# A change to a kernel

A Trainium2 kernel in raw Bass. Each change is traced through the code before it is run; then its result is given, and at the end why.

## The kernel

This version passes the check below. Parts that the changes do not touch are left out, as marked.

~~~python
from contextlib import ExitStack
import concourse.bass as bass
from concourse import mybir
F32 = mybir.dt.float32
F32R = mybir.dt.float32r
U32 = mybir.dt.uint32
I32 = mybir.dt.int32
BF16 = mybir.dt.bfloat16
ALU = mybir.AluOpType
ACT = mybir.ActivationFunctionType
AXX = mybir.AxisListType.X
P = 128
# ... lines 13 to 18 left out
ATTENTION_WIDTH = 1024
EXPERT_WIDTH = 128
BATCH_TOKENS = 256
BATCH_TILES = BATCH_TOKENS // P
# ... lines 23 to 25 left out
GROUP_START = [sum(GROUP_BATCHES[:g]) for g in range(GROUPS + 1)]
EARLY = GROUP_START[-1] - 1
SET_BATCHES = 2
SET_TILES = SET_BATCHES * BATCH_TILES
# ... lines 30 to 51 left out
def split_products(eng, out, left, right, first=True, last=True):
    eng.matmul(out, left[0], right[0], start=first, stop=False)
    eng.matmul(out, left[0], right[1], start=False, stop=False)
    return eng.matmul(out, left[1], right[0], start=False, stop=last)
class Shared:
    def __init__(self, ctx, nc, B, S, D, n_exp):
        def sb(name, shape, dt=F32):
            return ctx.enter_context(nc.sbuf_tensor(name, shape, dt))
        def sem(name):
            return ctx.enter_context(nc.semaphore(name))
        self.ident = sb("ident", [P, P])
        self.gate = sb("gate", [P, D // P, n_exp])
        self.gate_b = sb("gate_b", [P, n_exp])
        self.iota = sb("iota", [P, n_exp])
        self.rows = Ring(sb, sem, "rows", 3, [P, S // P, D], F32)
# ... lines 67 to 76 left out
        wv_at = -(-nc.sbuf_base // 32) * 32
        self.wv = [sb("wv" + part, [P, D // P, ATTENTION_WIDTH], F32R) for part in ("_hi", "_lo")]
        at = -(-nc.sbuf_base // 32) * 32
        self.wqk = [sb(n, [P, D // P, ATTENTION_WIDTH], F32R) for n in ("wq_hi", "wq_lo", "wk_hi", "wk_lo")]
        self.s_weights = [sem(f"s_weights{i}") for i in range(N_EXPERTS)]
        block = 4 * TOPK * D
        self.blocks = [nc.alloc_sbuf_tensor_at(f"block{n}", [P, TOPK * D], F32, offset=at + n * block)[:, :]
                       for n in range(len(self.wqk) * D // P * ATTENTION_WIDTH // (TOPK * D))]
        h1 = 2 * EXPERT_WIDTH
        spare = [nc.alloc_sbuf_tensor_at(f"spare{n}", [P, D // P, ATTENTION_WIDTH], F32, offset=wv_at + n * 4 * D // P * ATTENTION_WIDTH)
# ... lines 87 to 92 stand in the diff
        self.s_rows_out = [sem(f"s_rows_out{i}") for i in range(4)]
        self.s_zero = [sem(f"s_zero{g}") for g in range(GROUPS)]
        self.sorted_rows = [nc.dram_tensor(f"sorted_rows{g}", [2 * PAIRS_OF[g] * P, D], F32, kind="Internal").ap()
                            for g in range(GROUPS)]
        self.xn_rows = nc.dram_tensor("xn_rows", [EARLY, S, D], F32, kind="Internal").ap()
        self.router = Router(ctx, nc, self)
    def raw_weights(self, e):
        first, second = self.raw[e % len(self.raw)]
        return first.rearrange("p (k n) -> p k n", n=2 * EXPERT_WIDTH), second
    def load_weights(self, sp, e, w13T, w2T):
        first, second = self.raw_weights(e)
        sp.dma_start(first, w13T[e].rearrange("(k p) n -> p k n", p=P)).then_inc(self.s_weights[e], DMA)
        sp.dma_start(second, w2T[e]).then_inc(self.s_weights[e], DMA)
    def weights_here(self, eng, e):
        eng.wait_ge(self.s_weights[e], 3 * DMA)
# ... lines 108 to 111 left out
class Router:
    def __init__(self, ctx, nc, shared):
        def sb(what, shape, dt=F32):
            return ctx.enter_context(nc.sbuf_tensor("r_" + what, shape, dt))
        def sem(what):
            return ctx.enter_context(nc.semaphore("r_" + what))
        self.shared = shared
# ... lines 119 to 132 left out
        self.before = sb("before", [P, N_EXPERTS])
# ... lines 134 to 154 left out
    def choose(self, dve, s, k):
# ... lines 156 to 165 left out
        elif k == 2:
            self.chain(dve.tensor_tensor(self.bi[:, :, :], sc[:, :, :],
                                         self.shared.gate_b[:, :].unsqueeze(1).broadcast_to([P, SET_TILES, N_EXPERTS]), ALU.add))
        elif k in (3, 4):
# ... lines 170 to 172 left out
        elif k in (5, 6):
# ... lines 174 to 176 left out
        elif k == 7:
            self.chain(dve.tensor_copy(self.topf[:, :, :], self.topi[:, :, 0:TOPK]))
        elif k == 8:
# ... lines 180 to 182 left out
        elif k == 9:
            self.chain(dve.tensor_tensor(self.halves[:, :, :, :], onehot[:, :, 0:2, :], onehot[:, :, 2:4, :], ALU.add))
        elif k == 10:
            dve.tensor_tensor(self.mask[:, at, :], self.halves[:, :, 0, :], self.halves[:, :, 1, :], ALU.add).then_inc(
                self.s_mask, 1)
        elif k == 11:
            self.chain(dve.tensor_tensor(self.prod[:, :, :, :], onehot,
                                         sc[:, :, :].unsqueeze(2).broadcast_to([P, SET_TILES, TOPK, N_EXPERTS]), ALU.mult))
            self.chain_here(dve)
            self.chain(dve.reduce_sum(self.taken[:, :, :], self.prod[:, :, :, :], AXX))
        elif k == 12:
            self.chain(dve.reduce_sum(self.wsum[:, :], self.taken[:, :, :], AXX))
        elif k == 13:
            self.chain(dve.reciprocal(self.wrec[:, :], self.wsum[:, :]))
        else:
            dve.scalar_tensor_tensor(self.shared.weight[:, SET_TILES * s:SET_TILES * (s + 1), :], self.taken[:, :, :], ROUTE_SCALE,
                                     self.wrec[:, :].unsqueeze(2).broadcast_to([P, SET_TILES, TOPK]), ALU.mult,
                                     ALU.mult).then_inc(self.s_weight, 1)
# ... lines 201 to 219 left out
    PLACE_STEPS = 8
# ... lines 221 to 224 left out
    def place(self, dve, g, k):
# ... lines 226 to 234 left out
        elif k < 5:
# ... lines 236 to 239 left out
        elif k == 5:
# ... lines 241 to 243 left out
        elif k == 6:
# ... lines 245 to 248 left out
        elif k == 7:
            self.chain(dve.tensor_tensor(self.pos[:, 0:n, :], self.pos[:, 0:n, :],
                                         self.before[:, :].unsqueeze(1).broadcast_to([P, n, N_EXPERTS]), ALU.add))
        else:
            first = (k - self.PLACE_STEPS) * SET_TILES
            end = min(first + SET_TILES, n)
            at = REGION_START[g]
            prod = self.prod[:, 0:end - first, :, :]
            self.chain(dve.tensor_tensor(prod, self.onehot[:, at + first:at + end, :, :],
                                         self.pos[:, first:end, :].unsqueeze(2).broadcast_to([P, end - first, TOPK, N_EXPERTS]),
                                         ALU.mult))
            self.chain_here(dve)
            self.chain(dve.reduce_sum(self.places[:, first:end, :], prod, AXX))
    def row_of_place(self, dve, g, k):
# ... lines 263 to 267 left out
        if k == 0:
# ... lines 269 to 272 left out
            self.chain(dve.scalar_tensor_tensor(row, tile, -1.0, at, ALU.mult, ALU.add))
        elif k == 1:
# ... lines 275 to 278 left out
            self.chain(dve.scalar_tensor_tensor(row, row, float(QUAD_TILES), quad, ALU.mult, ALU.add))
        else:
            self.chain(dve.scalar_tensor_tensor(quad, quad, -1.0, tile, ALU.mult, ALU.add))
            self.chain_here(dve)
            first = GROUP_START[g] * BATCH_TILES
            dve.scalar_tensor_tensor(self.shared.slot[:, first:first + n, :].rearrange("p t j -> p (t j)"), quad, 1.0 / P, row,
                                     ALU.mult, ALU.add).then_inc(self.s_slot, 1)
def attention_phase(nc, shared, *operands):
    shared.attention_operands = operands
def emit_attention(nc, shared, ident_dram, gate_wT, gate_b, iota, x, ctxT, mask, wqT, wkT, wvT, woT, x2, w13_sT, w2_sT, w13T, w2T):
    B, S, D = x.shape
# ... lines 290 to 292 left out
    NT = S // P
    NK = D // P
    NP = H // 2
    NE = INNER // P
    G = B * H
    EXP_LAG, T_LAG, PV_LAG, SUM_LAG = 1, 3, 4, 5
    E_RING, PT_RING, QK_RING = 5, 3, 3
# ... lines 300 to 321 left out
    shared.scattered_before = scattered
# ... lines 323 to 327 left out
    with ExitStack() as ctx:
        def sb(name, shape, dt=F32):
            return ctx.enter_context(nc.sbuf_tensor(name, shape, dt))
        def sem(name):
            return ctx.enter_context(nc.semaphore(name))
        def pair_of(name, shape):
            return sb(name + "_hi", shape, F32R), sb(name + "_lo", shape, F32R)
        assert INNER == ATTENTION_WIDTH
        wq, wk = shared.wqk[0:2], shared.wqk[2:4]
        wv = shared.wv
        wo = pair_of("wo", [P, NE, D])
# ... lines 339 to 341 left out
        chunks = [(slice_rows(w, k)[:, c:c + CW], [part[:, k, c:c + CW] for part in parts])
                  for w, parts in ((wkT, wk), (wqT, wq), (wvT, wv)) for k in range(NK) for c in range(0, INNER, CW)]
        EC = CW // D
        chunks += [(woT[c * P:(c + EC) * P, :].rearrange("(k p) n -> p k n", p=P), [part[:, c:c + EC, :] for part in wo])
                   for c in range(0, NE, EC)]
        W_K = NK * INNER // CW
        W_Q, W_V, W_O = 2 * W_K, 3 * W_K, len(chunks)
        ident = shared.ident
        x_in = Ring(sb, sem, "x_in", 4, [P, NT, D], F32)
        c_in = Ring(sb, sem, "c_in", 2, [P, NK, S], F32)
# ... lines 352 to 355 left out
        xnT = [pair_of(f"xnT{i}", [P, NK, S]) for i in range(2)]
        cT = [pair_of(f"cT{i}", [P, NK, S]) for i in range(2)]
        V = sb("V", [P, NT, NP, 4, DH], F32R)
        att = pair_of("att", [P, NE, S])
        att_sum = [sb(f"att_sum{i}", [P, S]) for i in range(2)]
        K_HI, Q_HI, K_LO, Q_LO = range(4)
# ... lines 362 to 366 left out
        PT = [pair_of(f"PT{i}", [P, NT, S]) for i in range(PT_RING)]
# ... lines 368 to 384 left out
        sv = Ring(sb, sem, "sv", 2, [P, NT, D], F32)
# ... lines 386 to 393 left out
        pT = [ctx.enter_context(nc.psum_tensor(f"pT{i}", [P, NT, S], F32)) for i in range(2)]
# ... lines 395 to 406 left out
        uses, number = {}, {}
# ... lines 408 to 410 left out
        FIRST = -1
# ... lines 412 to 437 left out
        def start_up(weight, part):
            first = uses[FIRST]
# ... lines 440 to 460 left out
        def _(sp):
# ... lines 462 to 477 left out
            def load_weights(i):
                if i in left_by:
                    first = left_by[i]
                    if first < W_V:
                        sp.wait_ge(s_wlo, first + 1)
                    else:
                        sp.wait_ge(s_olo, first - W_V + 1)
                sp.dma_start(staged(i), chunks[i][0]).then_inc(s_stage[i], DMA)
# ... lines 486 to 500 left out
            def clear_sorted(g, n):
# ... lines 502 to 505 left out
                sp.dma_start(to[n], zeros.unsqueeze(1).broadcast_to([DH, CLEAR_ROWS // DH, D])).then_inc(shared.s_zero[g], DMA)
# ... lines 507 to 517 left out
            sp.dma_start(ident[:, :], ident_dram).then_inc(shared.s_ident, DMA)
# ... lines 519 to 532 left out
            for g in steps:
# ... lines 534 to 548 left out
                if g == SHARED_STEP - 6:
# ... lines 550 to 553 left out
                    sp.wait_ge(s_pj, number[("xT", B - 1)] + 1)
# ... lines 555 to 570 left out
        def _(pool):
# ... lines 572 to 583 left out
            def split_context(b):
# ... lines 585 to 587 left out
                hi, lo = cT[b % 2]
                pool.tensor_copy(hi[:, :, :], c_in.tile(b)[:, :, :]).then_inc(s_chi, 1)
                pool.wait_ge(s_chi, b + 1)
                pool.tensor_tensor(lo[:, :, :], c_in.tile(b)[:, :, :], f32(hi[:, :, :]), ALU.subtract).then_inc(s_clo, 1)
# ... lines 592 to 605 left out
            def apply_norm2(b):
# ... lines 607 to 610 left out
                for t in range(NT):
                    pool.tensor_scalar(xn2[b % 2][:, t, :], x_in.tile(b)[:, t, :], mv2[:, t, 0:1], rstd2[:, t:t + 1],
                                       ALU.subtract, ALU.mult).then_inc(s_xn2, 1)
# ... lines 614 to 625 left out
            for g in range(G):
                b, h = divmod(g, H)
                if W_V + g < W_O:
                    hi, lo = chunks[W_V + g][1]
                    pool.wait_ge(s_whi, W_V + g + 1)
                    pool.tensor_tensor(lo, staged(W_V + g), f32(hi), ALU.subtract).then_inc(s_olo, 1)
# ... lines 632 to 653 left out
        def _(pe):
# ... lines 655 to 659 left out
            def fill(what):
# ... lines 661 to 695 left out
                elif kind == "q":
# ... lines 697 to 699 left out
                    pe.wait_ge(s_pjfree, number[("xT", b)] + 1)
# ... lines 701 to 713 left out
                else:
# ... lines 715 to 717 left out
                    first, end = half_at * NE // 2, (half_at + 1) * NE // 2
# ... lines 719 to 774 left out
        def _(act):
            def weight_hi(i):
                act.wait_ge(s_stage[i], DMA)
                act.activation(chunks[i][1][0], staged(i), ACT.Copy).then_inc(s_whi, 1)
            def hi_part(what):
# ... lines 780 to 799 left out
                else:
                    if n >= QK_RING:
                        act.wait_ge(s_S, 2 * (n - QK_RING + 1))
                    last = act.activation(qk_sp[qk_buf(n)][:, K_HI if kind == "k" else Q_HI, :], ps[:, 0:S], ACT.Copy)
                last.then_inc(s_hi, 1)
            start_up(weight_hi, hi_part)
            for g in steps:
# ... lines 807 to 819 left out
                if 0 <= n < G:
# ... lines 821 to 824 left out
                    act.activation(att_sum[pair % 2][half(a), :], pV[n % 2][half(1 - a), 0:S], ACT.Copy).then_inc(s_small, 1)
                todo = uses.get(g, ())
# ... lines 827 to 829 left out
                if 0 <= m < G:
# ... lines 831 to 833 left out
                    act.activation(PT[m % PT_RING][0][:, :, :], pT[m % 2][:, :, :], ACT.Copy).then_inc(s_pthi, 1)
                for what in todo[1:]:
                    hi_part(what)
                if 0 <= n < G and n % 2:
# ... lines 838 to 842 left out
                    act.activation(att[0][:, j, :], att_sum[pair % 2][:, :], ACT.Copy).then_inc(s_atthi, 1)
                if g == H:
                    act.wait_ge(shared.s_gate, 3 * DMA)
                    act.activation(gate[:, :, 0:N_EXPERTS], shared.gate[:, :, :], ACT.Copy).then_inc(s_gatehi, 1)
                if g == SHARED_STEP:
                    act.wait_ge(s_pj, number[("v", B - 1, 2 * NT - 1)] + 1)
                    act.wait_ge(shared.s_sw, 2 * DMA)
                    act.activation(shared.sw13[0][:, :, 0:2 * EXPERT_WIDTH], c_in.tiles[0][:, :, :], ACT.Copy)
                    act.activation(shared.sw13[0][:, :, 2 * EXPERT_WIDTH:], shared.gate[:, :, :], ACT.Copy)
                    act.activation(shared.sw2[0], c_in.tiles[1][:, 0, :], ACT.Copy).then_inc(shared.s_swhi, 1)
# ... lines 853 to 856 left out
            act.activation(shared.warm[:, :], shared.gate_b[:, 0:1], ACT.Silu)
        @block.vector
        def _(dve):
# ... lines 860 to 869 left out
            def apply_norm(b, t):
                if t == 0:
                    dve.wait_ge(s_rstd, b + 1)
                    if b:
                        dve.wait_ge(s_pj, number[("xT", b - 1)] + 1)
                dve.tensor_scalar(xn[:, t, :], x_in.tile(b)[:, t, :], mv[:, t, 0:1], rstd[:, t:t + 1],
                                  ALU.subtract, ALU.mult).then_inc(s_xn, 1)
# ... lines 877 to 886 left out
            def lo_part(what):
# ... lines 888 to 900 left out
                if kind == "wo":
# ... lines 902 to 906 left out
                    last = dve.tensor_tensor(xt, ps[:, 0:D], xt, ALU.add)
# ... lines 908 to 911 left out
                if kind == "rT":
                    hi, lo = xrT
                    last = dve.tensor_tensor(lo[:, :, :], ps[:, :].rearrange("p (k s) -> p k s", k=NK), f32(hi[:, :, :]), ALU.subtract)
                elif kind == "xT":
                    hi, lo = xnT[n % 2]
                    last = dve.tensor_tensor(lo[:, :, :], ps[:, :].rearrange("p (k s) -> p k s", k=NK), f32(hi[:, :, :]), ALU.subtract)
                elif kind == "v":
                    half_at, t = divmod(what[2], NT)
                    j = half_at * NP // 2
                    hi, lo = (V[:, t, j:j + NP // 2, at, :] for at in (slice(0, 4, 3), slice(1, 3)))
                    last = dve.tensor_tensor(lo, ps[:, :].rearrange("p (j a d) -> p j a d", a=2, d=DH), f32(hi), ALU.subtract)
                else:
                    plain = qk_sp[qk_buf(n)]
                    hi, lo = (K_HI, K_LO) if kind == "k" else (Q_HI, Q_LO)
                    last = dve.tensor_tensor(plain[:, lo, :], ps[:, 0:S], f32(plain[:, hi, :]), ALU.subtract)
# ... lines 927 to 933 left out
            def weight_lo(i):
                hi, lo = chunks[i][1]
                dve.wait_ge(s_whi, i + 1)
                dve.tensor_tensor(lo, staged(i), f32(hi), ALU.subtract).then_inc(s_wlo, 1)
# ... lines 938 to 943 left out
            for g in steps:
# ... lines 945 to 967 left out
                todo = uses.get(g, ())
                for what in todo[:1]:
                    lo_part(what)
                if 0 <= g - T_LAG < G:
                    n = g - T_LAG
                    dve.wait_ge(s_pthi, n + 1)
                    hi, lo = PT[n % PT_RING]
                    dve.tensor_tensor(lo[:, :, :], pT[n % 2][:, :, :], f32(hi[:, :, :]), ALU.subtract).then_inc(s_ptlo, 1)
# ... lines 976 to 995 left out
                if g == SHARED_STEP + 1:
                    dve.wait_ge(shared.s_swhi, 1)
                    for at, source in ((slice(0, 2 * EXPERT_WIDTH), c_in.tiles[0]), (slice(2 * EXPERT_WIDTH, None), shared.gate)):
# ... lines 999 to 1008 left out
def count_of(kind, units):
    return sum(u[0] == kind for u in units)
def expert_phase(nc, shared, x2, comb_dram, w13T, w2T, w13_sT, w2_sT, out):
    emit_attention(nc, shared, *shared.attention_operands, w13_sT, w2_sT, w13T, w2T)
    B, S, D = x2.shape
    N_EXP = w13T.shape[0]
    INTER = w2T.shape[1]
    NT, NK = S // P, D // P
    H1 = 2 * INTER
    LAST = B - 1
    router = shared.router
    assert B == GROUP_START[-1] and N_EXP == N_EXPERTS and S == BATCH_TOKENS and EARLY == LAST
    PARKED = [0, 1, 2, 3, 4, LAST]
    LATE_AT = PARKED.index(LAST)
    units = [("dense", b) for b in PARKED]
    units += [("sorted", g, k) for g in range(GROUPS) for k in range(PAIRS_OF[g])]
    first_c = [sum(PAIRS_OF[:g]) for g in range(GROUPS + 1)]
    sorted_end = [len(PARKED) + first_c[g + 1] for g in range(GROUPS)]
    COMBINE = 4
    TILE_STEPS, LANDED = 1.82, 6
    gather_of, at = [], 0.0
    gathers_at = {}
    for n in range(B * NT):
        g = sum(n >= start * NT for start in GROUP_START[1:GROUPS])
        at = max(at + TILE_STEPS, sorted_end[g] - 1 + LANDED)
        gather_of.append(int(at))
        for j in range(TOPK):
            gathers_at.setdefault(int(at + j * TILE_STEPS / TOPK), []).append((n, j))
    gather_at = {}
    for n, step in enumerate(gather_of):
        gather_at.setdefault(step, []).append(n)
# ... lines 1040 to 1042 left out
    while waiting or joined:
        i = len(units)
        if joined and gather_of[joined[0] * NT] <= i + 2:
            units.append(("dense", joined.pop(0)))
        elif waiting and gather_of[waiting[0] * NT + 1] + COMBINE + 4 <= i:
            units.append(("dense", waiting.pop(0)))
        else:
            units.append(("none",))
    assert count_of("dense", units) == B
    U = len(units)
    at_dense = {u[1]: i for i, u in enumerate(units) if u[0] == "dense"}
    at_sorted = {first_c[u[1]] + u[2]: i for i, u in enumerate(units) if u[0] == "sorted"}
    in_turn = [u[1] for u in units if u[0] == "dense"]
    turn_of = {b: m for m, b in enumerate(in_turn)}
    before_last = [b for b in in_turn if b != LAST]
    PARK, AFTER, SUM = "park", "after", "sum"
    uses = []
# ... lines 1060 to 1072 stand in the diff
    loads_at, stores_at = {}, {}
    for n, (load, store, kind, b) in enumerate(uses):
        loads_at.setdefault(load, []).append(n)
# ... lines 1076 to 1082 stand in the diff
    SET = SETS - 1
    LATE_GROUP = GROUPS - 1
    CHOOSE_AT = LATE_AT + 1
    RANKS_AT = CHOOSE_AT + 9
# ... lines 1087 to 1090 left out
    for b in range(scattered, B):
# ... lines 1092 to 1095 left out
        for n in range(NT * TOPK):
            scatter_at.setdefault(int(at + n * BATCH_STEPS / (NT * TOPK)), []).append((b, n // TOPK, n % TOPK))
    def is_a(kind, i):
        return 0 <= i < U and units[i][0] == kind
    def is_last(i):
        return is_a("dense", i) and units[i][1] == LAST
    def works(i):
        return 0 <= i < U and units[i][0] != "none"
    def worked(i):
        return sum(u[0] != "none" for u in units[:max(i, 0)])
    def sorted_number(i):
        return first_c[units[i][1]] + units[i][2]
# ... lines 1108 to 1111 left out
    with ExitStack() as ctx:
        def sb(name, shape, dt=F32):
            return ctx.enter_context(nc.sbuf_tensor(name, shape, dt))
        def sem(name):
            return ctx.enter_context(nc.semaphore(name))
        def pair_of(name, shape):
            return sb(name + "_hi", shape, F32R), sb(name + "_lo", shape, F32R)
        sorted_rows = shared.sorted_rows
        expert_rows = [nc.dram_tensor(f"expert_rows{g}", [2 * PAIRS_OF[g] * P, D], F32, kind="Internal").ap()
                       for g in range(GROUPS)]
        w13 = pair_of("w13", [P, N_EXP, NK, H1])
        w2 = pair_of("w2", [P, N_EXP, D])
        assert H1 == 2 * EXPERT_WIDTH
        sw13, sw2 = shared.sw13, shared.sw2
        x_ln = [shared.rows.tile(2), sb("x_ln3", [P, NT, D])] + [shared.rows.tile(n) for n in range(2)]
        NLN = len(x_ln)
        s_xln = [shared.s_first_rows] + [sem(f"e_xln{n}") for n in range(1, NLN)]
        xn_last = sb("xn_last", [P, NT, D])
        s_xlast = sem("e_xlast")
        s_toscat = [sem(f"e_toscat{n}") for n in range(2)]
        acc_ring = {SUM: range(0, SUM_TILES), PARK: range(SUM_TILES, NACC), AFTER: range(SUM_TILES, NACC)}
        acc_of, acc_turn, held = [], [], {}
        for load, store, kind, b in uses:
# ... lines 1135 to 1137 left out
            acc_of.append(ring.start + n % len(ring))
            acc_turn.append(n // len(ring))
            before = [u for u in range(len(acc_of) - 1) if acc_of[u] == acc_of[-1]]
            assert not before or load >= uses[before[-1]][1], (uses[before[-1]], load)
        blocks = shared.blocks
        acc = [blocks[7][:, n * NT * D:(n + 1) * NT * D].rearrange("p (t d) -> p t d", d=D) for n in range(2)]
        acc += [sb(f"acc{n}", [P, NT, D]) for n in range(2, NACC)]
        s_accin, s_accout = [sem(f"e_accin{n}") for n in range(NACC)], [sem(f"e_accout{n}") for n in range(NACC)]
# ... lines 1146 to 1153 stand in the diff
        s_yst = [sem(f"e_yst{n}") for n in range(NYS)]
        NCB = 4
        cbuf = [blocks[n].rearrange("p (j d) -> p j d", d=D) for n in range(NCB)]
        s_cg = [sem(f"e_cg{n}") for n in range(NCB)]
        x_last = xg[NXG - 1][:, 0:NT, :]
        to_scatter = [cbuf[n][:, 0:NT, :] for n in range(2)]
        HELD = len(shared.raw)
        st6, mv = sb("est", [P, NT, 6]), sb("emv", [P, NT, 2])
        veps, rstd, nmr = (sb(f"e{what}", [P, NT]) for what in ("veps", "rstd", "nmr"))
        mhalf = sb("emhalf", [P, NT])
        expert_of = sb("expert_of", [1, 2 * first_c[-1]], I32)
        pT = [ctx.enter_context(nc.psum_tensor(f"epT{n}", [P, NK, S], F32)) for n in range(2)]
        pG = [ctx.enter_context(nc.psum_tensor(f"epG{n}", [P, NT, H1], F32)) for n in range(2)]
        pH = ctx.enter_context(nc.psum_tensor("epH", [P, 512], F32))
        pY = [ctx.enter_context(nc.psum_tensor(f"epY{n}", [P, NT, D], F32)) for n in range(2)]
        pR = ctx.enter_context(nc.psum_tensor("epR", [P, 512], F32))
        s_const = sem("e_const")
        s_whi, s_w2hi, s_w13lo, s_w2lo = sem("e_whi"), sem("e_w2hi"), sem("e_w13lo"), sem("e_w2lo")
        s_norm = sem("e_norm")
        VARIANCE, INVERSE, SHIFT, NORMED = 1, 2, 3, 4
        s_T, s_xhi, s_xlo = sem("e_T"), sem("e_xhi"), sem("e_xlo")
        s_GU, s_act, s_lg, s_hid = sem("e_GU"), sem("e_act"), sem("e_lg"), sem("e_hid")
        s_hT, s_hhi, s_hlo = sem("e_hT"), sem("e_hhi"), sem("e_hlo")
# ... lines 1177 to 1184 left out
        def dense_use(b):
            return use_of[PARK if b in PARKED else SUM if joins[b] else AFTER, b]
        def acc_here(eng, use):
            eng.wait_ge(s_accin[acc_of[use]], DMA * (acc_turn[use] + 1))
        block = ctx.enter_context(nc.Block())
        @block.sync
        def _(sp):
            def load_weights(e):
                sp.wait_ge(s_w13lo, e - HELD + 1)
                sp.wait_ge(s_w2lo, e - HELD + 1)
                shared.load_weights(sp, e, w13T, w2T)
            def load_last():
                sp.wait_ge(shared.s_rows_out[LAST % 4], DMA * (LAST // 4 + 1))
                sp.dma_start(x_last[:, :, :], rows_of(x2[LAST])).then_inc(s_xlast, DMA)
            def load_dense(b):
                m = before_last.index(b)
                if m >= NLN:
                    sp.wait_ge(s_T, worked(at_dense[before_last[m - NLN]]) + 1)
                if m in (2, 3):
                    kept = EARLY - 1 - (EARLY - 1 - m) % 2
                    sp.wait_ge(shared.s_xnout[m % 2], DMA * (kept // 2 + 1))
                sp.wait_ge(shared.s_xnout[b % 2], DMA * (b // 2 + 1))
                sp.dma_start(x_ln[m % NLN][:, :, :], rows_of(shared.xn_rows[b])).then_inc(s_xln[m % NLN], DMA)
            def load_acc(use):
                kind, b = uses[use][2:]
                if acc_of[use] < 2 and acc_turn[use] == 0:
                    sp.wait_ge(s_w13lo, N_EXP)
                    sp.wait_ge(s_w2lo, N_EXP)
                if acc_turn[use]:
                    sp.wait_ge(s_accout[acc_of[use]], DMA * acc_turn[use])
                summed = use_of.get((PARK, b)) if kind == SUM else use_of.get((SUM, b)) if kind == AFTER else None
# ... lines 1216 to 1220 left out
            def store_acc(use):
                kind, b = uses[use][2:]
                if kind != SUM or joins[b]:
                    sp.wait_ge(s_yde, turn_of[b] + 1)
                if kind == SUM:
                    sp.wait_ge(s_cadd, NT * (b + 1))
                finished = kind == AFTER or kind == SUM and (joins[b] or b in PARKED)
                sp.dma_start(rows_of(out[b] if finished else x2[b]), acc[acc_of[use]][:, :, :]).then_inc(s_accout[acc_of[use]], DMA)
            def load_sorted(i):
                g, k = units[i][1:]
                c = sorted_number(i)
                if k == 0:
                    for b in (GROUP_START[g + 1] - 2, GROUP_START[g + 1] - 1):
                        shared.scattered_here(sp, b)
                q = c // 2
                if q == NXG - 1:
                    sp.wait_ge(s_norm, NORMED)
                if q >= NXG:
                    sp.wait_ge(s_T, worked(at_sorted[2 * (q - NXG) + 1]) + 1)
                sp.dma_start(xg[q % NXG][:, :, :], rows_of(sorted_rows[g][k * S:(k + 2) * S, :])).then_inc(s_xg[q % NXG], DMA)
            def store_sorted(i):
                g, k = units[i][1:]
                c = sorted_number(i)
                q = c // 2
                sp.wait_ge(s_ysp, c + 1)
                sp.dma_start(rows_of(expert_rows[g][(k - 1) * S:(k + 1) * S, :]), ys[q % NYS][:, :, :]).then_inc(s_yst[q % NYS], DMA)
            def spread_experts(g):
# ... lines 1248 to 1255 stand in the diff
                        spread_experts(g)
                for e in weights_at.get(i, ()):
                    if e + HELD < N_EXP:
# ... lines 1259 to 1268 stand in the diff
                    load_acc(use)
            for n in range(NACC):
                sp.wait_ge(s_accout[n], DMA * acc_of.count(n))
        @block.gpsimd
        def _(pool):
# ... lines 1274 to 1278 left out
            def split_second(e):
# ... lines 1280 to 1282 left out
                pool.tensor_tensor(split2(e, 1), shared.raw_weights(e)[1], f32(split2(e, 0)), ALU.subtract).then_inc(s_w2lo, 1)
            def load_to_scatter(b):
# ... lines 1285 to 1287 left out
                else:
                    pool.wait_ge(s_w13lo, N_EXP)
                pool.wait_ge(shared.s_xnout[b % 2], DMA * (b // 2 + 1))
                pool.dma_start(to_scatter[n % 2], rows_of(shared.xn_rows[b])).then_inc(s_toscat[n % 2], DMA)
            def keep_pace(i):
                if worked(i - 1):
                    pool.wait_ge(s_GU, worked(i - 1))
# ... lines 1295 to 1309 left out
            def gather(n, j):
                g = sum(n // NT >= start for start in GROUP_START[1:GROUPS])
                if j == 0:
# ... lines 1313 to 1316 left out
                    if n == 0:
                        pool.wait_ge(s_w13lo, N_EXP)
                        pool.wait_ge(s_w2lo, N_EXP)
# ... lines 1320 to 1326 left out
            for i in STEPS:
# ... lines 1328 to 1343 left out
        def _(pe):
            def transposed(i):
                u = units[i]
                if is_last(i):
                    pe.wait_ge(s_norm, NORMED)
                    rows = xn_last
                elif u[0] == "dense":
                    m = before_last.index(u[1])
                    pe.wait_ge(s_xln[m % NLN], DMA * (m // NLN + 1))
                    rows = x_ln[m % NLN]
                else:
                    c = sorted_number(i)
                    q = c // 2
                    pe.wait_ge(s_xg[q % NXG], DMA * (q // NXG + 1))
                    rows = xg[q % NXG][:, quad_tiles(c), :]
                w = worked(i)
                if w >= 2:
                    pe.wait_ge(s_xlo, w - 1)
                for t in range(NT):
                    for k in range(NK):
                        last = pe.transpose(pT[w % 2][:, k, t * P:(t + 1) * P], rows[:, t, k * P:(k + 1) * P], shared.ident[:, :])
                last.then_inc(s_T, 1)
            experts = {}
            def gate_up(i):
                u, w = units[i], worked(i)
                pe.wait_ge(s_xlo, w + 1)
                if w >= 2:
                    pe.wait_ge(s_hid, w - 1)
                if u[0] == "dense":
                    if i == 0:
# ... lines 1374 to 1386 stand in the diff
                    if k2 == 0:
                        pe.wait_ge(s_et[g], DMA)
                        if g == 0:
                            pe.wait_ge(s_w13lo, N_EXP)
                    if k2 % 2 == 0:
                        _, values = nc.values_load_multi_w_load_instructions(
                            expert_of[0:1, 2 * (first_c[g] + k2):2 * (first_c[g] + k2) + 4], engines=[pe.engine], min_val=0, max_val=N_EXP - 1,
                            skip_runtime_bounds_check_because="held below the number of experts")
                        for n2 in range(4):
                            experts[g, 2 * k2 + n2] = values[n2]
# ... lines 1397 to 1403 stand in the diff
                w = worked(i)
                pe.wait_ge(s_hid, w + 1)
# ... lines 1406 to 1412 stand in the diff
                pe.wait_ge(s_hlo, w + 1)
                earlier = [n for n in range(i) if works(n)][:-1]
                done_d, done_s = (sum(is_a(kind, n) for n in earlier) for kind in ("dense", "sorted"))
                if done_d:
                    pe.wait_ge(s_yde, done_d)
                if done_s:
                    pe.wait_ge(s_ysp, done_s)
                if u[0] == "sorted" and u[1:] == (0, 0):
                    pe.wait_ge(s_w2lo, N_EXP)
                for t in range(NT):
                    if u[0] == "dense":
                        right = list(sw2)
                    else:
                        right = [w2e[:, bass.ds(experts[u[1], 2 * u[2] + t], 1), :] for w2e in w2]
# ... lines 1427 to 1440 stand in the diff
        def _(act):
            def weight_hi(e):
                shared.weights_here(act, e)
                a = shared.raw_weights(e)[0]
                act.activation(split13(e, 0), a, ACT.Copy).then_inc(s_whi, 1)
# ... lines 1446 to 1460 stand in the diff
                act.activation(router.sc[SET % 2][:, NT:2 * NT, :], pR[:, 0:NT * N_EXP].rearrange("p (t e) -> p t e", t=NT), ACT.Copy).then_inc(s_lg, 1)
            def hidden_hi(i):
                w = worked(i)
                act.wait_ge(s_hT, w + 1)
                if w >= 2:
                    act.wait_ge(s_y, w - 1)
                act.activation(hT[w % 2][0][:, :, :], pH[:, 0:NT * P].rearrange("p (t q) -> p t q", t=NT), ACT.Copy).then_inc(s_hhi, 1)
            def evict(i):
                c, w = sorted_number(i), worked(i)
                act.wait_ge(s_y, w + 1)
                q = c // 2
                if q >= NYS:
                    act.wait_ge(s_yst[q % NYS], DMA * (q // NYS))
                act.activation(ys[q % NYS][:, quad_tiles(c), :], pY[w % 2][:, :, :], ACT.Copy).then_inc(s_ysp, 1)
            def apply_norm():
                act.wait_ge(s_norm, SHIFT)
                for t in range(NT):
                    last = act.activation(xn_last[:, t, :], x_last[:, t, :], ACT.Identity,
# ... lines 1479 to 1496 stand in the diff
                    act.wait_ge(s_lg, 1)
                    router.exponentials(act, SET)
        @block.vector
        def _(dve):
# ... lines 1501 to 1505 left out
            def weight_lo(e):
                dve.wait_ge(s_whi, e + 1)
                dve.tensor_tensor(split13(e, 1), shared.raw_weights(e)[0], f32(split13(e, 0)), ALU.subtract).then_inc(s_w13lo, 1)
# ... lines 1509 to 1517 left out
            def shift():
                dve.wait_ge(s_norm, INVERSE)
                dve.scalar_tensor_tensor(nmr[:, :], mv[:, :, 0], -1.0, rstd[:, :], ALU.mult, ALU.mult).then_inc(s_norm, 1)
# ... lines 1521 to 1532 stand in the diff
                hi, lo = hT[w % 2]
                dve.tensor_tensor(lo[:, :, :], pH[:, 0:NT * P].rearrange("p (t q) -> p t q", t=NT), f32(hi[:, :, :]),
                                  ALU.subtract).then_inc(s_hlo, 1)
            def add_shared(i):
                b = units[i][1]
                use = dense_use(b)
                w = worked(i)
                dve.wait_ge(s_y, w + 1)
                acc_here(dve, use)
                to = acc[acc_of[use]]
                dve.tensor_tensor(to[:, :, :], pY[w % 2][:, :, :], to[:, :, :], ALU.add).then_inc(s_yde, 1)
            def combine(n):
# ... lines 1545 to 1551 stand in the diff
                    dve.wait_ge(router.s_weight, b // SET_BATCHES + 1)
                row = acc[acc_of[use]][:, t, :]
                for j in range(TOPK):
                    last = dve.scalar_tensor_tensor(row, cbuf[n % NCB][:, j, :], shared.weight[:, n, j:j + 1], row, ALU.mult, ALU.add)
                    if j < TOPK - 1:
# ... lines 1557 to 1579 stand in the diff
                    for k in range(2 * (i - CHOOSE_AT), min(2 * (i - CHOOSE_AT) + 2, router.SET_STEPS)):
                        router.choose(dve, SET, k)
                if i == RANKS_AT:
                    dve.wait_ge(s_rank, 1)
                    router.keep_ranks(dve, LATE_GROUP, pR).then_inc(s_placed, 1)
# ... lines 1585 to 1588 left out
                for n in gather_at.get(i - COMBINE, ()):
                    combine(n)
def program(nc, ins, out):
    B, S, D = ins["x"].shape
    n_exp = ins["gate_wT"].shape[1]
    x2 = nc.dram_tensor("x_plus_attention", [B, S, D], F32, kind="Internal").ap()
    comb = nc.dram_tensor("combination_weights", [B, n_exp, S], F32, kind="Internal").ap()
    with ExitStack() as ctx:
        shared = Shared(ctx, nc, B, S, D, n_exp)
        attention_phase(nc, shared, ins["ident"], ins["gate_wT"], ins["gate_b"], ins["iota"], ins["x"], ins["ctxT"],
                        ins["mask"], ins["wqT"], ins["wkT"], ins["wvT"], ins["woT"], x2)
        expert_phase(nc, shared, x2, comb, ins["w13T"], ins["w2T"], ins["w13_sT"], ins["w2_sT"], out)
def kernel(**inputs):
# ... lines 1602 to 1616 left out
    arrays["ident"] = np.eye(P, dtype=np.float32)
    arrays["iota"] = np.ascontiguousarray(np.broadcast_to(np.arange(n_exp, dtype=np.float32), (P, n_exp)))
    nc = bacc.Bacc("TRN2", target_bir_lowering=False, num_devices=1)
    ins = {n: nc.dram_tensor(f"in_{n}", a.shape, mybir.dt.from_np(a.dtype), kind="ExternalInput").ap()
# ... lines 1621 to 1625 left out
~~~

## The check

Each version is built for the chip and then run in the instruction-level simulator with its race detector on. The run must end, and the outputs must be finite and agree with the reference within bounds. A version can fail by a data race, a semaphore race, a deadlock, NaN or inf, wrong values, a read of memory that it has not written, or a refusal by the build. The simulator fills memory that was never written with NaN and refuses most reads of bytes that still belong to an earlier tile.

## Change 1, to the kernel above

~~~diff
--- before.py
+++ after.py
@@ -87,6 +87,9 @@
                  for n in range(2)]
         self.raw = [(w[:, 1, 512:512 + D // P * h1], w[:, 0, 512 + D:512 + 2 * D]) for w in spare]
         self.raw += [(block[:, 0:D // P * h1], block[:, D // P * h1:D // P * h1 + D]) for block in self.blocks]
+        self.x_third = [nc.alloc_sbuf_tensor_at(f"x_third{n}", [P, D // P, S], F32R, offset=wv_at + 4 * ((2 * n + 1) * ATTENTION_WIDTH + 512))
+                        for n in range(2)]
+        self.gate_third = nc.alloc_sbuf_tensor_at("gate_third", [P, S // P, EXPERT_WIDTH], F32, offset=wv_at + 4 * (512 + D))
         self.sw13 = [w[:, :, 0:2 * EXPERT_WIDTH + n_exp] for w in self.wv]
         self.sw2 = [w[:, 0, 512:512 + D] for w in self.wv]
         self.s_first_rows, self.s_sw, self.s_swhi, self.s_swlo = (sem(n) for n in ("s_first_rows", "s_sw", "s_swhi", "s_swlo"))
@@ -1060,13 +1063,13 @@
     for b in range(B):
         i, first, last = at_dense[b], gather_of[b * NT], gather_of[b * NT + 1]
         if b in PARKED:
-            uses.append((i + 1, i + 4, PARK, b))
+            uses.append((i + 2, i + 5, PARK, b))
             uses.append((first + 1, last + COMBINE + 2, SUM, b))
         elif b < first_tail:
             uses.append((first + 1, last + COMBINE + 2, SUM, b))
-            uses.append((i + 1, i + 4, AFTER, b))
+            uses.append((i + 2, i + 5, AFTER, b))
         else:
-            uses.append((min(i + 1, first + 1), max(i + 4, last + COMBINE + 2), SUM, b))
+            uses.append((min(i + 2, first + 1), max(i + 5, last + COMBINE + 2), SUM, b))
     uses.sort()
     use_of = {u[2:]: n for n, u in enumerate(uses)}
     joins = {b: b not in PARKED and b >= first_tail for b in range(B)}
@@ -1076,7 +1079,7 @@
         stores_at.setdefault(store, []).append(n)
     assert all(pairs % 2 == 0 for pairs in PAIRS_OF)
     SUM_TILES, NACC = 3, 7
-    STEPS = range(-5, max(stores_at) + 1)
+    STEPS = range(-6, max(stores_at) + 1)
     weights_at = {}
     for e in range(N_EXP):
         weights_at.setdefault(e * len(PARKED) // N_EXP - 1, []).append(e)
@@ -1146,8 +1149,9 @@
         NXG = 3
         xg = [sb(f"xg{n}", [P, QUAD_TILES, D]) for n in range(NXG)]
         s_xg = [sem(f"e_xg{n}") for n in range(NXG)]
-        xT = [pair_of(f"exT{n}", [P, NK, S]) for n in range(2)]
-        gate_act = [sb(f"gate_act{n}", [P, NT, INTER]) for n in range(2)]
+        xT = [pair_of(f"exT{n}", [P, NK, S]) for n in range(2)] + [shared.x_third]
+        gate_act = [sb(f"gate_act{n}", [P, NT, INTER]) for n in range(2)] + [shared.gate_third]
+        NXT, NGA = len(xT), len(gate_act)
         hT = [pair_of(f"ehT{n}", [P, NT, P]) for n in range(2)]
         NYS = 3
         ys = [blocks[4 + n].rearrange("p (t d) -> p t d", d=D) for n in range(NYS)]
@@ -1248,8 +1252,8 @@
                 sp.wait_ge(router.s_ended, g + 1)
                 sp.dma_start(expert_of[0:1, 2 * first_c[g]:2 * first_c[g + 1]], shared.ended[0:2 * PAIRS_OF[g], g:g + 1]).then_inc(s_et[g], DMA)
             for i in STEPS:
-                if is_a("dense", i + 4) and not is_last(i + 4) and i + 4:
-                    load_dense(units[i + 4][1])
+                if is_a("dense", i + 5) and not is_last(i + 5) and i + 5:
+                    load_dense(units[i + 5][1])
                 if i == -2:
                     load_last()
                     for g in range(LATE_GROUP):
@@ -1259,10 +1263,10 @@
                         load_weights(e + HELD)
                 if i == PLACE_AT + 8:
                     spread_experts(LATE_GROUP)
-                if is_a("sorted", i + 5) and sorted_number(i + 5) % 2 == 0:
-                    load_sorted(i + 5)
-                if is_a("sorted", i - 3) and sorted_number(i - 3) % 2:
-                    store_sorted(i - 3)
+                if is_a("sorted", i + 6) and sorted_number(i + 6) % 2 == 0:
+                    load_sorted(i + 6)
+                if is_a("sorted", i - 4) and sorted_number(i - 4) % 2:
+                    store_sorted(i - 4)
                 for use in stores_at.get(i, ()):
                     store_acc(use)
                 for use in loads_at.get(i, ()):
@@ -1374,13 +1378,13 @@
                         pe.wait_ge(shared.s_swlo, 1)
                     for t in range(NT):
                         for k in range(NK):
-                            last = split_products(pe, pG[w % 2][:, t, :], [a[:, k, t * P:(t + 1) * P] for a in xT[w % 2]],
+                            last = split_products(pe, pG[w % 2][:, t, :], [a[:, k, t * P:(t + 1) * P] for a in xT[w % NXT]],
                                                   [w13s[:, k, 0:H1] for w13s in sw13], k == 0, k == NK - 1)
                     if is_last(i):
                         for t in range(NT):
                             for k in range(NK):
                                 last = split_products(
-                                    pe, pR[:, t * N_EXP:(t + 1) * N_EXP], [a[:, k, t * P:(t + 1) * P] for a in xT[w % 2]],
+                                    pe, pR[:, t * N_EXP:(t + 1) * N_EXP], [a[:, k, t * P:(t + 1) * P] for a in xT[w % NXT]],
                                     [w13s[:, k, H1:H1 + N_EXP] for w13s in sw13], k == 0, k == NK - 1)
                 else:
                     g, k2 = u[1], u[2]
@@ -1397,7 +1401,7 @@
                     for t in range(NT):
                         e = experts[g, 2 * k2 + t]
                         for k in range(NK):
-                            last = split_products(pe, pG[w % 2][:, t, :], [a[:, k, t * P:(t + 1) * P] for a in xT[w % 2]],
+                            last = split_products(pe, pG[w % 2][:, t, :], [a[:, k, t * P:(t + 1) * P] for a in xT[w % NXT]],
                                                   [w13e[:, bass.ds(e, 1), k, :] for w13e in w13], k == 0, k == NK - 1)
                 last.then_inc(s_GU, 1)
             def hidden_T(i):
@@ -1406,7 +1410,7 @@
                 if w:
                     pe.wait_ge(s_hlo, w)
                 for t in range(NT):
-                    last = pe.transpose(pH[:, t * P:(t + 1) * P], gate_act[w % 2][:, t, :], shared.ident[:, :])
+                    last = pe.transpose(pH[:, t * P:(t + 1) * P], gate_act[w % NGA][:, t, :], shared.ident[:, :])
                 last.then_inc(s_hT, 1)
             def down(i):
                 u, w = units[i], worked(i)
@@ -1427,14 +1431,14 @@
                     last = split_products(pe, pY[w % 2][:, t, :], [a[:, t, :] for a in hT[w % 2]], right, True, True)
                 last.then_inc(s_y, 1)
             for i in STEPS:
-                if works(i + 1):
-                    transposed(i + 1)
+                if works(i + 2):
+                    transposed(i + 2)
                 if works(i):
                     gate_up(i)
-                if works(i - 1):
-                    hidden_T(i - 1)
                 if works(i - 2):
-                    down(i - 2)
+                    hidden_T(i - 2)
+                if works(i - 3):
+                    down(i - 3)
                 if i == RANKS_AT:
                     router.ranks(pe, LATE_GROUP, pR).then_inc(s_rank, 1)
         @block.scalar
@@ -1446,15 +1450,19 @@
             def x_hi(i):
                 w = worked(i)
                 act.wait_ge(s_T, w + 1)
-                if w >= 2:
-                    act.wait_ge(s_GU, w - 1)
-                act.activation(xT[w % 2][0][:, :, :], pT[w % 2][:, :, :], ACT.Copy).then_inc(s_xhi, 1)
+                if w >= NXT:
+                    act.wait_ge(s_GU, w - NXT + 1)
+                elif w == NXT - 1:
+                    act.wait_ge(s_w13lo, 1)
+                act.activation(xT[w % NXT][0][:, :, :], pT[w % 2][:, :, :], ACT.Copy).then_inc(s_xhi, 1)
             def gate_silu(i):
                 w = worked(i)
                 act.wait_ge(s_GU, w + 1)
-                if w >= 2:
-                    act.wait_ge(s_hT, w - 1)
-                act.activation(gate_act[w % 2][:, :, :], pG[w % 2][:, :, 0:INTER], ACT.Silu).then_inc(s_act, 1)
+                if w >= NGA:
+                    act.wait_ge(s_hT, w - NGA + 1)
+                elif w == NGA - 1:
+                    act.wait_ge(s_w2lo, 1)
+                act.activation(gate_act[w % NGA][:, :, :], pG[w % 2][:, :, 0:INTER], ACT.Silu).then_inc(s_act, 1)
             def keep_logits(i):
                 w = worked(i)
                 act.wait_ge(s_GU, w + 1)
@@ -1479,18 +1487,18 @@
                                           bias=nmr[:, t:t + 1], scale=rstd[:, t:t + 1])
                 last.then_inc(s_norm, 1)
             for i in STEPS:
-                if is_a("sorted", i - 3):
-                    evict(i - 3)
-                if works(i + 1):
-                    x_hi(i + 1)
+                if is_a("sorted", i - 4):
+                    evict(i - 4)
+                if works(i + 2):
+                    x_hi(i + 2)
                 for e in weights_at.get(i, ()):
                     weight_hi(e)
                 if works(i):
                     if is_last(i):
                         keep_logits(i)
                     gate_silu(i)
-                if works(i - 1):
-                    hidden_hi(i - 1)
+                if works(i - 2):
+                    hidden_hi(i - 2)
                 if is_last(i + 3):
                     apply_norm()
                 if i == CHOOSE_AT:
@@ -1521,12 +1529,12 @@
             def x_lo(i):
                 w = worked(i)
                 dve.wait_ge(s_xhi, w + 1)
-                hi, lo = xT[w % 2]
+                hi, lo = xT[w % NXT]
                 dve.tensor_tensor(lo[:, :, :], pT[w % 2][:, :, :], f32(hi[:, :, :]), ALU.subtract).then_inc(s_xlo, 1)
             def hidden(i):
                 w = worked(i)
                 dve.wait_ge(s_act, w + 1)
-                dve.tensor_tensor(gate_act[w % 2][:, :, :], pG[w % 2][:, :, INTER:H1], gate_act[w % 2][:, :, :], ALU.mult).then_inc(s_hid, 1)
+                dve.tensor_tensor(gate_act[w % NGA][:, :, :], pG[w % 2][:, :, INTER:H1], gate_act[w % NGA][:, :, :], ALU.mult).then_inc(s_hid, 1)
             def hidden_lo(i):
                 w = worked(i)
                 dve.wait_ge(s_hhi, w + 1)
@@ -1545,7 +1553,7 @@
                 b, t = divmod(n, NT)
                 use = use_of[SUM, b]
                 dve.wait_ge(s_cg[n % NCB], TOPK * DMA * (n // NCB + 1))
-                if joins[b] and at_dense[b] + 3 <= gather_of[n] + COMBINE:
+                if joins[b] and at_dense[b] + 4 <= gather_of[n] + COMBINE:
                     dve.wait_ge(s_yde, turn_of[b] + 1)
                 if t == 0:
                     acc_here(dve, use)
@@ -1557,23 +1565,23 @@
                         then(last)
                 last.then_inc(s_cadd, 1)
             for i in STEPS:
-                if is_a("dense", i - 3):
-                    b = units[i - 3][1]
+                if is_a("dense", i - 4):
+                    b = units[i - 4][1]
                     if joins[b]:
                         for n in range(b * NT, (b + 1) * NT):
                             if gather_of[n] + COMBINE < i:
                                 dve.wait_ge(s_cadd, n + 1)
-                    add_shared(i - 3)
+                    add_shared(i - 4)
                 if is_last(i + 4):
                     shift()
-                if works(i + 1):
-                    x_lo(i + 1)
+                if works(i + 2):
+                    x_lo(i + 2)
                 for e in weights_at.get(i, ()):
                     weight_lo(e)
                 if works(i):
                     hidden(i)
-                if works(i - 1):
-                    hidden_lo(i - 1)
+                if works(i - 2):
+                    hidden_lo(i - 2)
                 if is_last(i + 5):
                     statistics()
                 if 0 <= i - CHOOSE_AT < (router.SET_STEPS + 1) // 2:
~~~

### Trace

1. The hunks, in order.
- `Shared`: adds `x_third[0..1]` and `gate_third` at fixed addresses in the old `wv` region.
- `uses`: dense load/store steps move from i+1/i+4 to i+2/i+5.
- `STEPS` starts at -6.
- `xT` and `gate_act` get a third member, with NXT = NGA = 3.
- SP: `load_dense` at i+5, `load_sorted` at i+6, `store_sorted` at i-4.
- PE: indices become `% NXT` and `% NGA`; order is transposed(i+2), gate_up(i), hidden_T(i-2), down(i-3).
- ACT: `x_hi` and `gate_silu` get new waits on `s_GU`, `s_hT`, `s_w13lo`, `s_w2lo`; evict at i-4, hidden_hi at i-2.
- DVE: matching shifts, and `combine` tests `at_dense[b] + 4`.

2. Sizes. `sw2` is 512:512+D, and `raw` uses 512+D:512+2*D of a width of 1024. With `second` at 512+2D <= 1024 and D a multiple of 128, D is at most 256; TOPK=4 follows from the slices 0:2 and 2:4 of `onehot`. `raw` row 1 has 512 free elements and D//P*h1 = 512 fits exactly at D=256. So NK=2, S=256.
Spare n starts at wv_at + n*4*2048. `raw[n][0]` is row 1 from 512: wv_at + 4*(2048n+1024+512). `x_third[n]` is at 4*((2n+1)*1024+512), the same address, 2*256=512 elements. `gate_third` is at 4*(512+256), 256 elements, exactly `raw[0][1]`. No overlap with `sw13` (0:256+n_exp) or `sw2` (512:768) while n_exp <= 256.

3. Ring arithmetic for xT. Unit w writes `xT[w%3]`; the previous user is w-3, whose gate_up makes `s_GU` = w-2, and the wait is w-NXT+1 = w-2. For w=3 it is 1. Closed for hi. `x_lo` waits for `s_xhi` w+1, which follows the same wait, so lo closes too. For gate_act, w-3's transpose makes `s_hT` = w-2, and the wait is `w - NGA + 1` = w-2. Closed.

4. PSUM pairs. `pT[w%2]` is rewritten after `s_xlo` >= w-1, i.e. unit w-2 split. `pG[w%2]` waits for `s_hid` >= w-1. `pH` is single: `hidden_T` waits for `s_hlo` >= w. `pY` waits for `s_yde`/`s_ysp` over all earlier worked units except the newest. None depends on the distance between steps. Closed.

5. Could the new lags deadlock? Middle trip i=10: PE transposes 12 (needs x_lo(10), DVE step 8), gate_up(10), hidden_T(8), down(7) (needs hidden_lo(7), DVE step 9). ACT: evict of 6 needs down(6), PE step 9; x_hi(12) needs gate_up(9), PE step 9; gate_silu(10) needs hidden_T(7), PE step 9. DVE's add_shared of a dense unit needs that unit's down. All come from earlier steps or earlier in the step. For the last unit U-1, down runs at U+2 and a dense store at U+4, inside `max(stores_at)+1`. No cycle.

6. The batch LAST is unit 5. PE transposes it at i=3; `apply_norm` runs on ACT at i=2, `shift` on DVE at i=1, `statistics` at i=0. Correct order. `x_last` is `xg[2]`; the load of q=2 (unit 10) comes at i=4 and waits for NORMED. Closed.

7. Input and output rings. `load_dense` for m=4 comes at i=-1 and needs `s_T` >= 1; PE transposes unit 0 at i=-2. Load of q at i waits for the transpose of unit i+1, done at PE step i-1. Evict of an even unit c at c+4 needs the store for unit c-5, issued at step c-1. `load_sorted` of group 0 moves to i=0 and waits for `scattered_here`; the body and the pool scatter lines are left out, so that wait is not followed further. Closed as far as printed.

8. acc slots. PARK loads at 2,3,4,5,6,7 and stores at 5,6,7,8,9,10, in a ring of 4: the fifth load at 6 follows the store at 5. `combine` and `add_shared` on joined batches: DVE runs add_shared at at_dense+4 before combine in the same step, and the test uses +4 with <=. For gathers before that, `gather_of[n] + COMBINE < i` waits for `s_cadd`. Complementary.

9. First use of the third buffers: who else owns those bytes? Unit w=2 runs `x_hi(2)` on ACT at i=0, writing `raw[0][0]`. Its only new guard is `act.wait_ge(s_w13lo, 1)`, meaning expert 0 has been split. `x_lo(2)` writes `raw[1][0]` on DVE. If the raw slots were used once, DVE's weight_lo(1) would have to be complete before it; in program order it comes earlier for N_EXP of 7 or more (e*6//N_EXP-1 = -1 for e=1).

10. Are the raw slots used once? `blocks` has 4*2*1024/1024 = 8 members, so `raw` has 10 and HELD=10. SP runs `if e + HELD < N_EXP: load_weights(e + HELD)`, and that function waits for `s_w13lo, e - HELD + 1` and `s_w2lo, e - HELD + 1`, then fills `raw[e % 10]`. For e=10 the wait is 1 and the target is `raw[0]`.
The value of N_EXPERTS is in left-out lines. The code bears on it: reload is written out. The weights take N_EXP*6 KiB (w13 pair 4 KiB, w2 pair 2 KiB per expert). At 16 that is 96 KiB beside 48 KiB of wqk/wv, 12 KiB of xg, 10 KiB of acc, 8 KiB of xT and the rest: a nearly full SBUF against the about 208 KiB usable that the Trainium skill (SBUF) states, which explains carving a third buffer from old space. At 8 the carving would hardly be needed. So N_EXPERTS = 16 is the likely value.

11. `weights_here` asks for 3*DMA while `load_weights` prints two increments. The kernel passes, so something in left-out lines supplies the rest; it does not alter which bytes are loaded.

12. Run with 16. `weights_at`: e=0,1,2 at -1; 3,4,5 at 0; 6,7 at 1; 8,9,10 at 2; 11..13 at 3; 14,15 at 4. SP at i=-1 starts the DMAs of experts 10, 11, 12 into `raw[0..2]`, once experts 0, 1, 2 are split. ACT at i=0 writes `raw[0][0]` as `xT[2]` hi, released by the same `s_w13lo >= 1` that releases the DMA. Does any semaphore order the two? ACT first waits for `s_weights[10]` in weight_hi(10), at i=2, after x_hi(2). The DMA waits for no `s_xhi` or `s_GU`. Nothing orders them. PE reads `xT[2]` in gate_up(2) while the DMA may land; and if the DMA landed first, weight_hi(10) at i=2 reads the activations as expert 10's weights.
`raw[1][0]` has the same conflict: DMA of expert 11 against `x_lo(2)`. `raw[0][1]` likewise: DMA of expert 10's w2 against `gate_silu(2)`. Unit 5 writes `xT[2]` again at i=3.

13. Weighing. Rings, banks and step shifts close. The fault is the staging memory reused while late experts are still loaded into it: an unordered DMA write against an ACT write, on any schedule if N_EXPERTS exceeds 10. The race detector should meet it before any values are compared. The remaining doubt is the unprinted expert count. Forecast: a data race on `raw[0]`/`raw[1]`.

Verdict before the run: it fails with a data race (chance of passing: 16 in 100).

### Result

The version failed with a data race.

~~~text
RaceCondition: Single-core race (core 0)
WRITE(spare0_57) without proper synchronization with prior op WRITE(x_third0_59) which is Activation instruction #3049, but this WRITE is only synchronized with Activation instructions through #3046. The current op is SDMA packets on HWDGE queue of SP (qSPDynamicHW) engines 0,1,2,3,4,5,6,7,8,9,10,11,12,13,14,15 (#1403 on engine 0).
Prior Instruction I-56261 : ACT Activation wait:S[e_w13lo]>=1 out=[dt.float32r@x_third0_59_set:[[512, 128], [1, 512]]] in=[dt.float32@epT0_set:[[512, 128], [1, 512]], 0, 1, 0] func=ActivationFunctionType.Copy  update:S[e_xhi]++1
Current Instruction I-39970 :  SP DMACopy wait:S[e_w2lo]>=1 out=[dt.float32@spare0_57_set+1536:[[2048, 128], [256, 2], [1, 256]]] in=[dt.float32@in_w13T_set+655360:[[256, 128], [32768, 2], [1, 256]]] queue=qSPDynamicHW mode=Copy oob_is_err=True cce_op=AluOpType.bypass single_packet=False ant_dge_precooked=True  update:S[s_weights10]+=16
~~~

## Trying a fix

Step 12 found it: x_hi(2)'s write of x_third0 meets expert 10's SP load of spare0 (offset 655360 = 10*65536, s_weights10). Late loads need other slots, raw[2] to raw[7], with waits eight experts back; x_lo's raw[1] needs s_w13lo >= 2.

~~~diff
--- before.py
+++ after.py
@@ -101,5 +101,6 @@
         self.router = Router(ctx, nc, self)
     def raw_weights(self, e):
-        first, second = self.raw[e % len(self.raw)]
+        kept = len(self.x_third)
+        first, second = self.raw[e if e < kept else kept + (e - kept) % (len(self.raw) - kept)]
         return first.rearrange("p (k n) -> p k n", n=2 * EXPERT_WIDTH), second
     def load_weights(self, sp, e, w13T, w2T):
@@ -1163,4 +1164,5 @@
         to_scatter = [cbuf[n][:, 0:NT, :] for n in range(2)]
         HELD = len(shared.raw)
+        RELOADED = HELD - len(shared.x_third)
         st6, mv = sb("est", [P, NT, 6]), sb("emv", [P, NT, 2])
         veps, rstd, nmr = (sb(f"e{what}", [P, NT]) for what in ("veps", "rstd", "nmr"))
@@ -1195,6 +1197,6 @@
         def _(sp):
             def load_weights(e):
-                sp.wait_ge(s_w13lo, e - HELD + 1)
-                sp.wait_ge(s_w2lo, e - HELD + 1)
+                sp.wait_ge(s_w13lo, e - RELOADED + 1)
+                sp.wait_ge(s_w2lo, e - RELOADED + 1)
                 shared.load_weights(sp, e, w13T, w2T)
             def load_last():
@@ -1454,5 +1456,5 @@
                     act.wait_ge(s_GU, w - NXT + 1)
                 elif w == NXT - 1:
-                    act.wait_ge(s_w13lo, 1)
+                    act.wait_ge(s_w13lo, 2)
                 act.activation(xT[w % NXT][0][:, :, :], pT[w % 2][:, :, :], ACT.Copy).then_inc(s_xhi, 1)
             def gate_silu(i):
~~~

Experts 10 to 15 would fill blocks 0 to 5, so no DMA touches the third buffers after their experts are split. Later users of those blocks wait for N_EXP splits, and no space is added. SP now waits for up to eight splits at step 0; a left-out Pool scatter ahead of split 7 could deadlock that. A second fault hidden by the race weighs more, likely in left-out step distances. Chance of passing: 66 in 100.

The patched version passed the check.

The run confirms that the reported race is gone; the patched version was not run on a chip. The new slots cure it and give up some prefetch distance: expert 10's load waits for expert 2's split. "raw[1] needs s_w13lo >= 2" is unproven by a run: no run tested that hunk alone. "Experts 10 to 15" guesses the left-out count of 16.

## Why change 1 failed

The rule, from the message and the code: with no barrier or drain between them, two writes to the same bytes from different engines or queues must be ordered by a semaphore wait or a chain of them, and a release that both wait for does not order one after the other. The passing kernel had no third buffers over `raw`. A chip can be harmed: the Trainium skill (DMA) gives the completion semaphore as the ordering an author has, so the load may overwrite activations before `gate_up(2)` reads them, or be overwritten before `weight_hi(10)` reads it.

The trace in hindsight. The forecast was right. Steps 10 and 12 decided it. Step 10's expert count of 16 was an inference from left-out lines; the message settles that expert 10 exists, hence more than 10 experts, though not 16. Step 11 rested on left-out increments. The further conflict of step 12, expert 11 against `x_lo(2)`, follows from the code if there are more than 11 experts, but is not named by the message. Step 12 is false on `raw[0][1]` at its own count of 16: at i=2 ACT runs `weight_hi(10)`, which waits for `s_weights[10]`, before `gate_silu(2)`, so the DMA of expert 10's w2 is ordered before that write. What no printed wait orders there is `split_second(10)`, which reads `raw[0][1]`, against `gate_silu(2)`, whose only wait on the w2 splits is for `s_w2lo` >= 1; most of the Pool program is left out. The patched version has none of these conflicts, since experts 10 and 11 go to `raw[2]` and `raw[3]`.

To carry over. When a new buffer is laid over staging memory, list every later refill of that memory, modulo reuse included. A wait for the first occupant's release does not order the new buffer against a refill that the same release starts.
